# A change to a kernel

A Trainium2 kernel in Tile for eight cores. Each change is traced through the code before it is run; then its result is given, and at the end why.

## The inputs

From the reference program:

~~~python
kernel_name = 'mk_hybrid_d1_jaxref_r4_dce767'
_drawn_inputs = setup_float32
def setup_float32(seed: int=0):
    np.random.seed(seed)
    _w = jnp.asarray
    def _L0_attn_a_setup():
        import jax, jax.numpy as jnp
        import numpy as np
        B, L, D, H = (8, 1024, 256, 16)
        DK = D // H
        key = jax.random.key(0)
        x = jax.random.normal(key, (B, L, D), dtype=jnp.float32)
        return {'x': x}
    _L0_attn_a_in = _L0_attn_a_setup()
    def _L0_attn_b_setup():
        import jax, jax.numpy as jnp
        import numpy as np
        import math
        B, T, C = (4, 512, 256)
        H, DQK, DV = (16, 64, 64)
        key = jax.random.key(0)
        k1, k2, k3, k4, k5 = jax.random.split(key, 5)
        x_q = jax.random.normal(k1, (B, T, C), dtype=jnp.float32)
        w_q = jax.random.normal(k2, (H, DQK, C), dtype=jnp.float32) / math.sqrt(C)
        w_k = jax.random.normal(k3, (H, DQK, C), dtype=jnp.float32) / math.sqrt(C)
        w_v = jax.random.normal(k4, (H, DV, C), dtype=jnp.float32) / math.sqrt(C)
        w_o = jax.random.normal(k5, (DV * H, C), dtype=jnp.float32) / math.sqrt(C)
        return {'x_q': x_q, 'w_q': w_q, 'w_k': w_k, 'w_v': w_v, 'w_o': w_o}
    _L0_attn_b_in = _L0_attn_b_setup()
    def _L0_ffn_setup():
        import jax, jax.numpy as jnp
        import numpy as np
        NUM_EXPERTS = 8
        EXPERT_CAPACITY = 2.0
        DIM = 256
        HIDDEN_DIM = 1024
        key = jax.random.key(0)
        k_x, k_g, k_w1, k_w2 = jax.random.split(key, 4)
        n, t, d, f, e = (8, 256, DIM, HIDDEN_DIM, NUM_EXPERTS)
        x = jax.random.normal(k_x, (n, t, d), dtype=jnp.float32)
        gate_w = jax.random.normal(k_g, (e, d), dtype=jnp.float32) * 0.02
        w1 = jax.random.normal(k_w1, (e, d, f), dtype=jnp.float32) * 0.02
        w2 = jax.random.normal(k_w2, (e, f, d), dtype=jnp.float32) * 0.02
        return {'x': x, 'gate_w': gate_w, 'w1': w1, 'w2': w2}
    _L0_ffn_in = _L0_ffn_setup()
    _d = {'L0_attn_a_x': _L0_attn_a_in['x'], 'L0_attn_b_w_q': _L0_attn_b_in['w_q'], 'L0_attn_b_w_k': _L0_attn_b_in['w_k'], 'L0_attn_b_w_v': _L0_attn_b_in['w_v'], 'L0_attn_b_w_o': _L0_attn_b_in['w_o'], 'L0_ffn_gate_w': _L0_ffn_in['gate_w'], 'L0_ffn_w1': _L0_ffn_in['w1'], 'L0_ffn_w2': _L0_ffn_in['w2']}
    _x0 = _d['L0_attn_a_x']
    _d['L0_attn_a_x'] = jax.random.normal(jax.random.fold_in(jax.random.key(0), 1), (4, 1024, 256), dtype=_x0.dtype)
    del _x0
    return _d
def setup_float32(seed=0):
    import zlib
    import numpy as np
    out = dict(_drawn_inputs(seed))
    spreads = {}
    factors = {}
    for name, (base, spread) in spreads.items():
        noise = np.random.default_rng([zlib.crc32(name.encode()), seed]).standard_normal(out[name].shape)
        drawn = base * np.exp(spread * noise) if base else spread * noise
        out[name] = jnp.asarray(drawn.astype(out[name].dtype))
    for name, factor in factors.items():
        out[name] = (out[name] * factor).astype(out[name].dtype)
    return out
def setup_inputs():
    return {k: jnp.asarray(v).astype(jnp.bfloat16) for k, v in setup_float32(0).items()}
~~~

## The kernel

This version passes the check below. Parts that the changes do not touch are left out, as marked.

~~~python
import numpy as np
from concourse import bass, mybir, masks
import concourse.tile as tile
from concourse.libnrt import (
    PhysicalAddress,
    get_dma_mask_from_physical,
    logical_to_physical_core_id,
)
F32 = mybir.dt.float32
BF16 = mybir.dt.bfloat16
F16 = mybir.dt.float16
U16 = mybir.dt.uint16
I32 = mybir.dt.int32
ALU = mybir.AluOpType
ACTF = mybir.ActivationFunctionType
AX = mybir.AxisListType
POOL = mybir.EngineType.Pool
PI = float(np.pi)
GROUPS = [list(range(8))]
K = 256
NT = 8
NG = 16
ROUNDS = 5
def input_shard_spec():
    b = ("core_a", "core_b")
    return {
        "L0_attn_a_x": (b, None, None),
        "L0_attn_b_w_q": ("hbm", None, None),
        "L0_attn_b_w_k": ("hbm", None, None),
        "L0_attn_b_w_v": ("hbm", None, None),
        "L0_attn_b_w_o": ("hbm", None),
        "L0_ffn_w1": ("hbm", None, None),
        "L0_ffn_w2": ("hbm", None, None),
    }
def phys_of(logical, node_id_4):
    return logical_to_physical_core_id(logical, node_id_4 & 1, trn_type="TRN2")
class Kern:
    def __init__(self, tc, ins, outs):
        self.tc, self.nc, self.ins, self.out = tc, tc.nc, ins, outs[0]
        self.turn = 0
    def send(self, transfers_of, dsts, srcs, count, expected_ns=None):
        tc = self.tc
        with tc.collective(replica_groups=GROUPS, shared_outs=dsts, sems=1, alternate_barrier_sems=True) as cc:
# ... lines 44 to 70 left out
            if not callable(count):
                cc.wait_inc(cc.sems[0], count, acquire=dsts, expected_ns=expected_ns)
    def rsqrt(self, out, var, n):
        nc = self.nc
        v = self.sm.tile([128, n], F32, name="rs_v")
        nc.vector.tensor_scalar(out=v[:], in0=var, scalar1=1e-5, scalar2=None, op0=ALU.add)
        nc.gpsimd.tensor_tensor(out=out, in0=v[:], in1=self.mhalf[:, 0:n], op=ALU.pow)
    def norm_state(self):
        return (
            self.sm.tile([128, NT, 6], F32, name="ln_st"), self.sm.tile([128, NT, 2], F32, name="ln_mv"),
            self.sm.tile([128, NT], F32, name="ln_rstd"), self.sm.tile([128, NT], F32, name="ln_nb"),
        )
    def norm_stats(self, L, blk, blocks):
        nc = self.nc
        st, mv, rstd, _ = L
        lo, hi = blocks[0], blocks[-1] + 1
        for b in blocks:
            nc.vector.bn_stats(out=st[:, b, :], in_=blk(b))
            nc.vector.bn_aggr(out=mv[:, b, :], in_=st[:, b, :])
        self.rsqrt(rstd[:, lo:hi], mv[:, lo:hi, 1], hi - lo)
# ... lines 91 to 108 left out
    def norm_chunk(self, L, blk, xn, blocks):
        self.norm_stats(L, blk, blocks[0:2])
        self.norm_apply(L, blk, xn, blocks[0:2], True)
        self.norm_stats(L, blk, blocks[2:4])
        self.norm_apply(L, blk, xn, blocks[2:4], False)
    def transpose_chunk(self, xn, blocks, dst):
        nc = self.nc
        runs = [[0, 4]] if blocks[3] - blocks[0] == 3 else [[0, 2], [2, 4]]
        for c in range(2):
            ps = self.psum.tile([128, 1024], BF16, name="ps_xt", tag="two", bufs=2)
            for j, b in enumerate(blocks):
                nc.tensor.transpose(ps[:, j * 128 : j * 128 + 128], xn[:, b, c * 128 : c * 128 + 128], self.ident[:])
            for lo, hi in runs:
                (nc.vector.tensor_copy if c == 0 else nc.scalar.copy)(
                    dst(c, blocks[lo], blocks[hi - 1] + 1), ps[:, lo * 128 : hi * 128]
                )
    def ps1(self, name, dtype=F32, tag=None):
        if tag is None:
            self.turn ^= 1
            tag = "ab"[self.turn]
        return self.psum.tile([128, 512] if dtype == F32 else [128, 1024], dtype, name=name, tag=tag, bufs=2)
    def ps2(self, name, shape):
        return self.psum.tile(shape, F32, name=name, tag="two", bufs=2)
    def setup(self):
        nc, ins = self.nc, self.ins
        cp = self.const
        self.x = cp.tile([128, NT, 256], BF16, name="x")
# ... lines 136 to 144 left out
        self.gw = cp.tile([8, 256], BF16, name="gw")
        nc.sync.dma_start(out=self.gw[0:4, :], in_=gw[bass.ds(half_sp * 4, 4), :])
        nc.sync.dma_start(out=self.gw[4:8, :], in_=gw[bass.ds(4 - half_sp * 4, 4), :])
        self.ident = cp.tile([128, 128], BF16, name="ident")
        masks.make_identity(nc, self.ident[:])
        self.ones = cp.tile([128, 128], BF16, name="ones")
        nc.vector.memset(self.ones[:], 1.0)
        self.mhalf = cp.tile([128, NT], F32, name="mhalf")
        nc.vector.memset(self.mhalf[:], -0.5)
        self.upper = cp.tile([128, 128], BF16, name="upper")
# ... lines 155 to 158 left out
        it = cp.tile([128, 16], I32, name="iota_i")
        nc.gpsimd.iota(it[:], pattern=[[1, 16]], base=0, channel_multiplier=0)
        self.iota16 = cp.tile([128, 16], F16, name="iota16")
        nc.vector.tensor_copy(self.iota16[:], it[:, 0:16])
        ip = cp.tile([128, 12], I32, name="iota_p")
# ... lines 164 to 166 left out
        self.tok2 = cp.tile([128, NT], F16, name="tok2")
        nc.vector.tensor_copy(self.tok2[:], ip[:, 0:8])
        self.pidx = cp.tile([128, 2], F32, name="pidx")
        nc.vector.tensor_copy(self.pidx[:], ip[:, 8:10])
        iq = cp.tile([16, 128], I32, name="iota_q")
        nc.gpsimd.iota(iq[:].rearrange("m (a k) -> m a k", k=16), pattern=[[0, 8], [1, 16]], base=0, channel_multiplier=0)
        self.rep = cp.tile([16, 128], F16, name="rep")
        nc.vector.tensor_tensor(out=self.rep[:], in0=iq[:], in1=ip[0:16, 10:11].to_broadcast([16, 128]), op=ALU.is_equal)
        nc.vector.tensor_scalar(out=ip[:, 11:12], in0=ip[:, 10:11], scalar1=4, scalar2=None, op0=ALU.arith_shift_right)
        self.sel8 = cp.tile([128, 8], F32, name="sel8")
        nc.vector.tensor_tensor(out=self.sel8[:], in0=it[:, 0:8], in1=ip[:, 11:12].to_broadcast([128, 8]), op=ALU.is_equal)
        nc.vector.tensor_scalar(out=self.sel8[:], in0=self.sel8[:], scalar1=1.0 / 1024, scalar2=None, op0=ALU.mult)
        self.head2 = cp.tile([128, 128], BF16, name="head2")
# ... lines 180 to 182 left out
        self.grid0 = cp.tile([128, 4, NG], F32, name="grid0")
# ... lines 184 to 187 left out
        same = cp.tile([64, 4, NG], F32, name="same")
        first = cp.tile([64, 1], F32, name="first")
        pk = cp.tile([64, 2], I32, name="pk")
        ek = cp.tile([64, 4, NG], I32, name="ek")
# ... lines 192 to 198 left out
        self.wsel = cp.tile([64, ROUNDS, 4, NG], BF16, name="wsel")
        row = cp.tile([64, 4, NG], F32, name="selrow")
# ... lines 201 to 208 left out
        self.gT = cp.tile([128, 2, 8], BF16, name="gT")
        ps = self.ps1("ps_g", BF16)
# ... lines 211 to 213 left out
    def load_weights(self, after):
        nc, ins, cp = self.nc, self.ins, self.const
        self.wraw = self.act.tile([128, 3, 4, 256], BF16, name="wraw", tag="P")
        self.wo = cp.tile([128, 4, 256], BF16, name="wo")
        self.w1 = cp.tile([128, 4, 2, 1024], BF16, name="w1")
        self.w2 = cp.tile([128, 4, 8, 256], BF16, name="w2")
        q = nc.sync
        def load(dst, first, src):
            nc.gpsimd.tensor_copy(first, after)
            q.dma_start(out=dst, in_=src)
# ... lines 224 to 232 left out
    def transpose_weights(self):
        nc, cp = self.nc, self.const
        self.wT = cp.tile([128, 3, 2, 512], BF16, name="wT")
        for i in range(3):
            ps = self.ps1("ps_w", BF16)
            for c in range(2):
                for a in range(4):
                    nc.tensor.transpose(
                        ps[:, c * 512 + a * 128 : c * 512 + a * 128 + 128],
                        self.wraw[:, i, a, c * 128 : c * 128 + 128], self.ident[:],
                    )
            nc.scalar.copy(self.wT[:, i].rearrange("p c f -> p (c f)"), ps[:])
    def stage_a(self):
        nc, tc = self.nc, self.tc
        x = self.x
        L = self.norm_state()
        _, mv, rstd, _ = L
        xblk = lambda b: x[:, b, :]
        xn = self.act.tile([128, NT, 256], BF16, name="xn_a", tag="xn", bufs=2)
        hs = self.sm.tile([128, 4, 8, 16], F32, name="hs", bufs=1)
# ... lines 253 to 258 left out
        mp = self.sm.tile([128, 4, 16], F32, name="mp")
        nc.vector.scalar_tensor_tensor(
            out=mp[:], in0=mv[:, 0:4, 0:1].to_broadcast([128, 4, 16]), scalar=-16.0, in1=hs[:, :, 0, :], op0=ALU.mult, op1=ALU.add
        )
        nc.vector.scalar_tensor_tensor(
            out=mp[:], in0=mp[:], scalar=1.0 / 64, in1=rstd[:, 0:4].unsqueeze(2).to_broadcast([128, 4, 16]),
            op0=ALU.mult, op1=ALU.mult,
        )
        mall = self.const.tile([128, 8, 64], F32, name="mall")
# ... lines 268 to 277 left out
        m2 = self.sm.tile([128, 2, 2, 64], F32, name="m2")
        nc.vector.tensor_tensor(out=m2[:], in0=mav[:, 0:2], in1=mav[:, 2:4], op=ALU.add)
        mb = self.sm.tile([128, 2, 64], BF16, name="mb")
        for q in range(2):
            sl = bass.ds(self.half_dve if q == 0 else self.other_dve, 1)
            nc.vector.tensor_tensor(out=mb[:, q : q + 1, :], in0=m2[:, 0, sl, :], in1=m2[:, 1, sl, :], op=ALU.add)
        self.load_weights(mall[:, 0, 0:1])
        mT = self.act.tile([16, 8, 128], BF16, name="mT")
        for q in range(2):
            ps = self.ps1("ps_m", BF16)
            for b in range(4):
                nc.tensor.transpose(ps[0:16, b * 128 : b * 128 + 128], mb[:, q, b * 16 : b * 16 + 16], self.ident[:])
            nc.vector.tensor_copy(mT[:, q * 4 : q * 4 + 4, :].rearrange("k b t -> k (b t)"), ps[0:16, 0:512])
        ab = self.act.tile([128, 4, 1024], BF16, name="ab", tag="b8a")
        s2 = self.act.tile([128, 4, 1024], BF16, name="s2", tag="b8b")
        nm = self.sm.tile([128, 2, 4], F32, name="nm")
        for i in range(4):
            ps = self.ps2("ps_ang", [128, 1024])
            for h in range(2):
# ... lines 297 to 299 left out
                )
            nc.vector.tensor_scalar(out=ab[:, i, :], in0=ps[:], scalar1=PI, scalar2=-PI, op0=ALU.min, op1=ALU.max)
            nc.scalar.activation(out=ab[:, i, :], in_=ab[:, i, :], func=ACTF.Sin, scale=0.5)
        for i in range(4):
            nc.vector.tensor_tensor_reduce(
                out=s2[:, i, :], in0=ab[:, i, :], in1=ab[:, i, :], scale=1.0, scalar=0.0, op0=ALU.mult, op1=ALU.max,
                accum_out=nm[:, 0, i : i + 1],
            )
            nc.vector.tensor_scalar(
                out=nm[:, 1, i : i + 1], in0=nm[:, 0, i : i + 1], scalar1=-1.0, scalar2=None, op0=ALU.mult
            )
        es = self.sm.tile([128, 4], F32, name="es")
        ri = self.sm.tile([128, 4], F32, name="ri")
        eT = self.act.tile([128, 8, 512], BF16, name="eT", tag="b8c")
        for i in range(4):
# ... lines 315 to 317 left out
            )
            nc.vector.reciprocal(ri[:, i : i + 1], es[:, i : i + 1])
        x1 = [self.act.tile([128, 2, 2, 256], BF16, name="x1_%d" % q) for q in range(2)]
        blk = lambda b: x1[b % 4 // 2][:, b // 4, b % 2, :]
        for q in range(2):
            x1o = self.act.tile([128, 2, 256], BF16, name="x1o_%d" % q)
            for i in (2 * q, 2 * q + 1):
                ps = self.ps1("ps_eT", BF16)
                for j in range(NT):
                    nc.tensor.transpose(ps[:, j * 128 : j * 128 + 128], ab[:, i, j * 128 : j * 128 + 128], self.ident[:])
                nc.vector.tensor_copy(
                    eT[:, :, i * 128 : i * 128 + 128], ps[:].rearrange("p (j t) -> p j t", j=8)
                )
                po = self.ps1("ps_o")
                for j in range(NT):
                    nc.tensor.matmul(
                        po[:, 0:256], lhsT=eT[:, j, i * 128 : i * 128 + 128], rhs=xn[:, j, :], start=j == 0, stop=j == NT - 1
                    )
                nc.vector.scalar_tensor_tensor(
                    out=x1o[:, i % 2, :], in0=po[:, 0:256], scalar=ri[:, i : i + 1], in1=x[:, i, :], op0=ALU.mult, op1=ALU.add
                )
            def plan(rank, q=q, x1o=x1o):
                dst = x1[q][:, rank % 2]
                return [(rank, dst, x1o[:]), (rank ^ 1, dst, x1o[:])]
# ... lines 342 to 345 left out
    def accs(self, tag):
        return [self.ps1("ps_acc%d" % i, tag=tag) for i in range(2)]
    def merge(self, acc, blocks, xr):
        nc = self.nc
        yb = self.act.tile([128, 4, 256], BF16, name="m_yb", tag="m_yb", bufs=2)
        yp = self.act.tile([128, 4, 256], BF16, name="m_yp", tag="m_yp", bufs=2)
        for i, copy in enumerate((nc.scalar.copy, nc.vector.tensor_copy)):
            copy(yb[:, 2 * i : 2 * i + 2, :].rearrange("p b d -> p (b d)"), acc[i][:])
        def add(src):
            for j in range(4):
                o = j % 2 * 256
                nc.tensor.matmul(
                    acc[j // 2][:, o : o + 256], lhsT=self.ident[:], rhs=src(j), start=False, stop=True,
                    skip_group_check=True,
                )
        add(lambda j: xr(blocks[j]))
        self.send(lambda r: [(r ^ 1, yp[:], yb[:])], [yp[:]], [yb[:]], 16, expected_ns=2000)
        add(lambda j: yp[:, j, :])
        def blk(b):
            j = b - blocks[0]
            return acc[j // 2][:, j % 2 * 256 : j % 2 * 256 + 256]
        return blk
    def normed(self, source, dst, name):
        nc = self.nc
        L = self.norm_state()
        xn = self.act.tile([128, NT, 256], BF16, name="xn_" + name, tag="xn", bufs=2)
        xb = self.act.tile([128, NT, 256], BF16, name="xb_" + name, tag="xb", bufs=2)
        xr = None
        for blocks, blk, acc in source:
            self.norm_chunk(L, blk, xn, blocks)
            self.transpose_chunk(xn, blocks, dst)
            if acc is None:
                xr = blk
            else:
                for i, copy in enumerate((nc.scalar.copy, nc.vector.tensor_copy)):
                    b = blocks[2 * i]
                    copy(xb[:, b : b + 2, :].rearrange("p b d -> p (b d)"), acc[i][:])
        return xr or (lambda b: xb[:, b, :])
    def ffn(self, source, lay, chunk_done=None):
        nc = self.nc
        xt = self.act.tile([128, 1024, 2], BF16, name="xt2", tag="xt")
        xr = self.normed(source, lambda c, lo, hi: xt[:, lo * 128 : hi * 128, c], "f%d" % lay)
        ps = self.ps1("ps_sc")
        for b in range(NT):
            for c in range(2):
                nc.tensor.matmul(
                    ps[:, b * 8 : b * 8 + 8], lhsT=xt[:, b * 128 : b * 128 + 128, c], rhs=self.gT[:, c, :],
                    start=c == 0, stop=c == 1,
                )
        sc = ps[:, 0:64].rearrange("p (b e) -> p b e", e=8)
        mx = self.sm.tile([128, NT], F32, name="g_mx")
        d = self.sm.tile([128, NT, 8], F32, name="g_d")
        sm = self.sm.tile([128, NT], F32, name="g_sm")
        p = self.sm.tile([128, NT, 4], F32, name="g_p")
        nc.vector.tensor_reduce(out=mx[:], in_=sc, axis=AX.X, op=ALU.max)
        nc.vector.tensor_tensor(out=d[:], in0=sc, in1=mx[:].unsqueeze(2).to_broadcast([128, NT, 8]), op=ALU.subtract)
        nc.scalar.activation(out=d[:], in_=d[:], func=ACTF.Exp)
        nc.vector.tensor_reduce(out=sm[:], in_=d[:], axis=AX.X, op=ALU.add)
        nc.vector.reciprocal(sm[:], sm[:])
        nc.vector.tensor_tensor(
            out=p[:], in0=d[:, :, 0:4], in1=sm[:].unsqueeze(2).to_broadcast([128, NT, 4]), op=ALU.mult
        )
        pk = self.sm.tile([128, NT, 4], F32, name="g_pk")
        nc.gpsimd.tensor_scalar(out=pk[:], in0=p[:], scalar1=1024.0, scalar2=None, op0=ALU.mult)
        mk = self.sm.tile([128, NT, 4, NG], BF16, name="s_mk")
        pbc = p[:].unsqueeze(3).to_broadcast([128, NT, 4, NG])
        pth = self.ps1("ps_thr", tag="a")
        thr = self.grid0[:]
        for r in range(ROUNDS):
            nc.vector.tensor_tensor(out=mk[:], in0=pbc, in1=thr.unsqueeze(1).to_broadcast([128, NT, 4, NG]), op=ALU.is_ge)
            pc = self.ps1("ps_cnt", tag="b")
            for b in range(NT):
                nc.tensor.matmul(
# ... lines 419 to 421 left out
            ge = self.sm.tile([64, 1], BF16, name="s_ge")
            nc.vector.tensor_scalar(out=ge[:], in0=pc[0:64, 0:1], scalar1=K - 0.5, scalar2=None, op0=ALU.is_ge)
            nc.tensor.matmul(
                pth[:, 0:64], lhsT=ge[:].to_broadcast([64, 128]), rhs=self.wsel[:, r].rearrange("p e k -> p (e k)"),
                start=r == 0, stop=True, skip_group_check=True,
            )
            thr = pth[:, 0:64].rearrange("p (e k) -> p e k", k=NG)
        lo = thr[:, :, 0]
        m8 = self.sm.tile([128, NT, 8], BF16, name="s_m8")
        bc = lambda a: a.unsqueeze(1).to_broadcast([128, NT, 4])
        nc.vector.scalar_tensor_tensor(
            out=m8[:, :, 0:4], in0=p[:], scalar=-float(NG) ** -ROUNDS, in1=bc(lo), op0=ALU.add, op1=ALU.is_ge
        )
        nc.vector.tensor_tensor(out=m8[:, :, 4:8], in0=p[:], in1=bc(lo), op=ALU.is_ge)
        nc.vector.tensor_tensor(out=m8[:, :, 4:8], in0=m8[:, :, 4:8], in1=m8[:, :, 0:4], op=ALU.subtract)
        pcs = self.ps1("ps_cs")
        m8f = m8[:].rearrange("p b e -> p (b e)")
        nc.tensor.matmul(pcs[:, 0:64], lhsT=self.upper[:], rhs=m8f, start=True, stop=False, skip_group_check=True)
        for s in range(1, NT):
# ... lines 441 to 443 left out
            )
        png = self.ps1("ps_ng")
        for b in range(NT):
            nc.tensor.matmul(png[:, 0:4], lhsT=self.ones[:], rhs=m8[:, b, 0:4], start=b == 0, stop=b == NT - 1)
        R = self.sm.tile([128, 4], F32, name="s_R")
        nc.vector.tensor_scalar(out=R[:], in0=png[:, 0:4], scalar1=-1.0, scalar2=float(K), op0=ALU.mult, op1=ALU.add)
        cs = pcs[:, 0:64].rearrange("p (b e) -> p b e", e=8)
        sl = self.sm.tile([128, NT, 4], F32, name="s_sl")
        kp = self.sm.tile([128, NT, 4], F32, name="s_kp")
        slb = self.sm.tile([128, NT, 4], BF16, name="s_slb")
        si = self.sm.tile([128, 3, NT, 4], I32, name="s_si")
        nc.vector.tensor_tensor(out=kp[:], in0=cs[:, :, 4:8], in1=bc(R[:]), op=ALU.is_le)
        nc.vector.tensor_tensor(out=sl[:], in0=cs[:, :, 4:8], in1=bc(R[:]), op=ALU.min)
        nc.vector.tensor_tensor(out=kp[:], in0=kp[:], in1=m8[:, :, 4:8], op=ALU.mult)
        nc.vector.tensor_tensor(out=sl[:], in0=sl[:], in1=cs[:, :, 0:4], op=ALU.add)
        nc.vector.tensor_tensor(out=kp[:], in0=kp[:], in1=m8[:, :, 0:4], op=ALU.add)
        nc.vector.tensor_tensor(out=slb[:], in0=sl[:], in1=kp[:], op=ALU.mult)
        nc.vector.tensor_scalar(out=si[:, 0], in0=slb[:], scalar1=-1.0, scalar2=None, op0=ALU.add)
        nc.vector.tensor_scalar(out=si[:, 1], in0=si[:, 0], scalar1=4, scalar2=None, op0=ALU.arith_shift_right)
        nc.vector.tensor_scalar(out=si[:, 2], in0=si[:, 0], scalar1=15, scalar2=None, op0=ALU.bitwise_and)
        A = self.sm.tile([128, NT, 4, 16], F16, name="s_A", bufs=1)
        B = self.sm.tile([128, NT, 4, 16], F16, name="s_B", bufs=1)
        BV = self.sm.tile([128, 2, NT, 4, 16], F16, name="s_BV", bufs=1)
        idx = self.sm.tile([128, 4, 16], U16, name="s_idx", bufs=1)
        ix16 = self.sm.tile([16, 4, 64], F16, name="s_ix16")
        xin = self.act.tile([128, 4 * K, 2], BF16, name="xin", tag="xin")
        GT = self.act.tile([128, 4, 2, 1024], BF16, name="GT", tag="GT")
        gs = self.sm.tile([128, 4, 2], F32, name="s_gs")
        gst = self.sm.tile([128, 4, 2, 8], F32, name="s_gst")
        i16 = self.iota16[:].unsqueeze(1).to_broadcast([128, NT * 2, 16]).rearrange("p (b e) k -> p b e k", e=2)
        def rows(e):
            pr = self.ps2("ps_row", [128, 1024])
            for b in range(NT):
                nc.tensor.matmul(
                    pr[:, b * 128 : b * 128 + 128], lhsT=slb[:, b, e : e + 1].to_broadcast([128, 128]),
                    rhs=self.ident[:], start=True, stop=True,
                )
            if e >= 2:
                return pr
            row = self.act.tile([128, 1024], BF16, name="row", tag="row", bufs=2)
            nc.scalar.copy(row[:], pr[:])
            return row
        def combine(e, row):
            for h in range(2):
                nc.vector.tensor_scalar(
                    out=GT[:, e, h, :], in0=row[:], scalar1=self.pidx[:, h : h + 1], scalar2=None, op0=ALU.is_equal
                )
        def onehot(dst, k, q):
            es = slice(2 * q, 2 * q + 2)
            nc.vector.tensor_tensor(
                out=dst[:, :, es], in0=si[:, k, :, es].unsqueeze(3).to_broadcast([128, NT, 2, 16]), in1=i16, op=ALU.is_equal
            )
        def tokens(q):
            es = slice(2 * q, 2 * q + 2)
            nc.vector.tensor_tensor(
                out=BV[:, 0, :, es], in0=B[:, :, es],
                in1=self.tok2[:].unsqueeze(2).unsqueeze(3).to_broadcast([128, NT, 2, 16]), op=ALU.mult,
            )
        def weights(q):
            es = slice(2 * q, 2 * q + 2)
            nc.gpsimd.tensor_tensor(
                out=BV[:, 1, :, es], in0=pk[:, :, es].unsqueeze(3).to_broadcast([128, NT, 2, 16]), in1=B[:, :, es],
                op=ALU.mult,
            )
        def slots_mm(k, q):
            po = self.ps1("ps_ix")
            for e in (2 * q, 2 * q + 1):
                for b in range(NT):
                    nc.tensor.matmul(
                        po[0:16, e * 16 : e * 16 + 16], lhsT=A[:, b, e, :], rhs=BV[:, k, b, e, :],
                        start=b == 0, stop=b == NT - 1,
                    )
            return po
        def slots_16(k, q, po):
            c = slice(q * 32, q * 32 + 32)
            nc.vector.tensor_copy(ix16[:, 2 * k + q, c], po[0:16, c])
        def slots_rep(k, q):
            pr = self.ps1("ps_ixr")
            nc.tensor.matmul(
                pr[:, 0:32], lhsT=self.rep[:], rhs=ix16[:, 2 * k + q, q * 32 : q * 32 + 32], start=True, stop=True
            )
            return pr
        def gather(q, pr):
            ix = idx[:, 2 * q : 2 * q + 2, :].rearrange("p e j -> p (e j)")
            nc.vector.tensor_copy(ix, pr[:, 0:32])
            nc.gpsimd.indirect_copy(xin[:, 2 * q * K : 2 * (q + 1) * K, :], xt[:], ix, True)
        def slot_weights(q, pr):
            g = gst[:, 2 * q : 2 * q + 2]
            nc.vector.tensor_tensor(
                out=g, in0=pr[:, 0:32].rearrange("p (e h j) -> p e h j", e=2, h=2),
                in1=self.sel8[:].unsqueeze(1).unsqueeze(2).to_broadcast([128, 2, 2, 8]), op=ALU.mult,
            )
            nc.vector.tensor_reduce(out=gs[:, 2 * q : 2 * q + 2, :], in_=g, axis=AX.X, op=ALU.add)
        h2 = self.act.tile([128, 4, 2, 256], BF16, name="h2", tag="h2")
        hTs = {}
        def up(e):
            hT = hTs[e] = self.act.tile([128, 8, K], BF16, name="hT", tag="hT", bufs=2)
            for f2 in range(4):
                ps = self.ps1("ps_h")
                for f in (2 * f2, 2 * f2 + 1):
                    for c in range(2):
# ... lines 545 to 551 left out
        def down(e):
            hT = hTs[e]
            for s in range(2):
                ps = self.ps1("ps_h2")
                for f in range(8):
                    nc.tensor.matmul(
                        ps[:, 0:256], lhsT=hT[:, f, s * 128 : s * 128 + 128], rhs=self.w2[:, e, f, :],
                        start=f == 0, stop=f == 7,
                    )
                nc.vector.tensor_scalar(
                    out=h2[:, e, s, :], in0=ps[:, 0:256], scalar1=gs[:, e, s : s + 1], scalar2=None, op0=ALU.mult
                )
        with self.tc.manual_schedule(engines={mybir.EngineType.PE, mybir.EngineType.DVE}):
# ... lines 565 to 589 left out
            slot_weights(1, pr)
            combine(0, r0)
            combine(1, r1)
            up(0)
            r2 = rows(2)
            up(1)
            r3 = rows(3)
            down(0)
            combine(2, r2)
            up(2)
            down(1)
            combine(3, r3)
            up(3)
            down(2)
            down(3)
        def scatter(b, out, first):
            for e in range(4):
                for s in range(2):
                    nc.tensor.matmul(
                        out, lhsT=GT[:, e, s, b * 128 : b * 128 + 128], rhs=h2[:, e, s, :],
                        start=first and e == 0 and s == 0, stop=e == 3 and s == 1, skip_group_check=True,
                    )
        if chunk_done is None:
# ... lines 613 to 620 left out
        yb = self.act.tile([128, NT, 256], BF16, name="yb", tag="b8c")
        xy = self.act.tile([128, NT, 256], F32, name="xy", tag="b8a")
        for b2 in range(4):
            ps = self.ps1("ps_y")
            for j in range(2):
                scatter(2 * b2 + j, ps[:, j * 256 : j * 256 + 256], j == 0)
            nc.scalar.copy(yb[:, 2 * b2 : 2 * b2 + 2, :].rearrange("p b d -> p (b d)"), ps[:])
            for j in range(2):
                nc.vector.tensor_tensor(
                    out=xy[:, 2 * b2 + j, :], in0=ps[:, j * 256 : j * 256 + 256], in1=xr(2 * b2 + j), op=ALU.add
                )
            if b2 % 2:
                chunk_done(b2 // 2, yb, xy)
    def attention(self, source):
        nc = self.nc
        EN = mybir.EngineType
        xt = self.act.tile([128, 2, 1024], BF16, name="xt", tag="xt")
        xr = self.normed(source, lambda c, lo, hi: xt[:, c, lo * 128 : hi * 128], "b")
        qT = self.act.tile([128, 4, 1024], BF16, name="qT", tag="b8a")
        kT = self.act.tile([128, 4, 1024], BF16, name="kT", tag="b8b")
        v = self.act.tile([128, NT, 8, 65], BF16, name="v", tag="G")
        nc.gpsimd.memset(v[:, :, :, 64:65], 1.0)
        y = self.act.tile([128, NT, 512], BF16, name="y_at", tag="b8c")
        yT = self.act.tile([128, 4, 1024], BF16, name="yT_at", tag="GT")
        esc = self.sm.tile([128, 4], F32, name="a_esc", bufs=1)
        rcs = self.sm.tile([128, 16, 4], F32, name="a_rcs", bufs=1)
        sqs = {}
        def qk_chunk(a, i, h, tag="b"):
            ps = self.ps1("ps_qk", tag=tag)
            for c in range(2):
                nc.tensor.matmul(
                    ps[:], lhsT=self.wT[:, i, c, a * 128 : a * 128 + 128], rhs=xt[:, c, h * 512 : h * 512 + 512],
                    start=c == 0, stop=c == 1,
                )
            t = (kT if i else qT)[:, a, h * 512 : h * 512 + 512]
            if a not in sqs:
                sqs[a] = self.act.tile([128, 2, 1024], BF16, name="sq", tag="sq", bufs=1)
            sq = sqs[a][:, i, h * 512 : h * 512 + 512]
            return ps, t, sq
        def qk_step(a, i, h):
            ps, t, sq = qk_chunk(a, i, h)
            nc.vector.tensor_copy(t, ps[:])
            nc.gpsimd.tensor_tensor(out=sq, in0=t, in1=t, op=ALU.mult)
        oks = {}
        def norms(a):
            pn = self.ps1("ps_n", tag="b")
            hsel = self.head2[:].rearrange("p (u k) -> p u k", k=64)[:, :, 0]
            for b in range(NT):
                for i in range(2):
                    nc.tensor.matmul(
                        pn[:, 2 * b : 2 * b + 2], lhsT=sqs[a][:, i, b * 128 : b * 128 + 128], rhs=hsel,
                        start=i == 0, stop=i == 1,
                    )
            nm = self.sm.tile([128, 1], F32, name="a_nm")
            ok = oks[a] = self.sm.tile([128, 1], BF16, name="a_ok")
            nc.vector.tensor_reduce(out=nm[:], in_=pn[:, 0:16], axis=AX.X, op=ALU.max)
            nc.vector.tensor_scalar(out=ok[:], in0=nm[:], scalar1=480.0, scalar2=None, op0=ALU.is_le)
        def count(a):
            pc = self.ps1("ps_c", tag="b")
            nc.tensor.matmul(pc[:, 0:1], lhsT=self.ones[:], rhs=oks[a][:], start=True, stop=True)
            nc.vector.tensor_scalar(
                out=esc[:, a : a + 1], in0=pc[:, 0:1], scalar1=127.5, scalar2=0.125, op0=ALU.is_ge, op1=ALU.mult
            )
        def values(b, tag, copy):
            ps = self.ps1("ps_v", tag=tag)
            for c in range(2):
                nc.tensor.matmul(
                    ps[:], lhsT=xt[:, c, b * 128 : b * 128 + 128], rhs=self.wT[:, 2, c, :], start=c == 0, stop=c == 1
                )
            copy(v[:, b, :, 0:64], ps[:].rearrange("p (h d) -> p h d", h=8))
        steps = []
        for hp in range(4):
            for th, groups in ((1, ([4], [5, 7], [6], [0], [1], [2], [3])), (0, ([0], [1, 3], [2]))):
                for n, g in enumerate(groups):
                    steps.append((hp, th, g, n == 0, n == len(groups) - 1))
        N, PER = len(steps), len(steps) // 4
        span = lambda th, sb: (max(sb * 128, th * 512), min(512, th * 512 + 512 - sb * 128))
        Es, pys = {}, {}
        def scores(i):
            hp, th, g, _, _ = steps[i]
            ps = self.ps2("ps_s", [128, 2, 512])
            E = Es[i] = self.act.tile([128, 2, 512], BF16, name="E", tag="E", bufs=6)
            o = 0
            for sb in g:
                t0, w = span(th, sb)
                for u in range(2):
                    r = slice(u * 64, u * 64 + 64)
                    nc.tensor.matmul(
                        ps[:, u, o : o + w], lhsT=kT[r, hp, sb * 128 : sb * 128 + 128], rhs=qT[r, hp, t0 : t0 + w],
                        start=True, stop=True,
                    )
                o += w
            nc.scalar.activation(out=E[:, :, 0:o], in_=ps[:, :, 0:o], func=ACTF.Exp, scale=esc[:, hp : hp + 1])
        def mask(i):
            hp, th, g, _, _ = steps[i]
            o = 0
            for sb in g:
                if sb >= 4 * th:
                    nc.vector.tensor_tensor(
                        out=Es[i][:, :, o : o + 128], in0=Es[i][:, :, o : o + 128],
                        in1=self.upper[:].unsqueeze(1).to_broadcast([128, 2, 128]), op=ALU.mult,
                    )
                o += span(th, sb)[1]
        def combine(i):
            hp, th, g, first, last = steps[i]
            if first:
                pys[hp, th] = [self.ps1("ps_ya", tag="a"), self.ps1("ps_yb", tag="a")]
            py, E = pys[hp, th], Es.pop(i)
            for u in range(2):
                o = 0
                for n, sb in enumerate(g):
                    t0, w = span(th, sb)
                    tb0 = t0 // 128
                    for tb in range(tb0, tb0 + w // 128):
                        c, e = (tb - 4 * th) * 65, o + tb * 128 - t0
                        nc.tensor.matmul(
                            py[u][:, c : c + 65], lhsT=E[:, u, e : e + 128], rhs=v[:, sb, hp * 2 + u, :],
                            start=first and n == 0 and tb == tb0, stop=last, skip_group_check=True,
                        )
                    o += w
            if last:
                for u in range(2):
                    self.normalise(y, rcs, py[u], th, hp * 2 + u)
        def flag():
            okm = self.sm.tile([128, 1], BF16, name="a_okm")
            oki = self.sm.tile([1, 1], I32, name="a_oki")
            nc.vector.tensor_reduce(out=okm[:], in_=esc[:], axis=AX.X, op=ALU.min)
            ps = self.ps1("ps_ok", tag="b")
            nc.tensor.matmul(ps[0:1, 0:1], lhsT=okm[:], rhs=self.ones[:, 0:1], start=True, stop=True)
            nc.vector.tensor_scalar(out=oki[:], in0=ps[0:1, 0:1], scalar1=8.0, scalar2=None, op0=ALU.mult)
            return oki
        work = {}
        turn = lambda th, a: lambda: self.y_transposed(th, a, y, yT)
        put = lambda hp, j, f: work.setdefault(hp * PER + j, []).append(f)
        for b in range(4):
            put(0, b // 2, lambda b=b: values(b, "b", nc.vector.tensor_copy))
        for hp in range(3):
            late = 2 if hp == 0 else 0
            for n, (i, h) in enumerate(((1, 1), (0, 1), (1, 0), (0, 0))):
                put(hp, n + late, lambda a=hp + 1, i=i, h=h: qk_step(a, i, h))
            put(hp, 8 if late else 7, lambda a=hp + 1: norms(a))
            put(hp, 9 if late else 8, lambda a=hp + 1: count(a))
            put(hp + 1, 0, turn(1, hp))
            put(hp + 1, 4, turn(0, hp))
        state = {}
        put(3, 1, lambda: state.update(oki=flag()))
        with self.tc.manual_schedule(engines={EN.PE, EN.DVE, EN.Activation}):
            warm = self.sm.tile([128, 1], F32, name="a_warm")
            nc.scalar.activation(out=warm[:], in_=xt[:, 0, 0:1], func=ACTF.Exp, scale=0.0)
            ch = [qk_chunk(0, i, h, tag) for i, h, tag in ((1, 1, "a"), (0, 1, "a"), (1, 0, "b"), (0, 0, "b"))]
            for n in (0, 2):
                for m in (n, n + 1):
                    if m % 2:
                        nc.scalar.activation(out=ch[m][2], in_=ch[m][0][:], func=ACTF.Square)
                    nc.vector.tensor_copy(ch[m][1], ch[m][0][:])
                nc.scalar.activation(out=ch[n][2], in_=ch[n][0][:], func=ACTF.Square)
            values(4, "a", nc.scalar.copy)
            values(5, "a", nc.scalar.copy)
            norms(0)
            values(6, "a", nc.scalar.copy)
            count(0)
            values(7, "a", nc.scalar.copy)
            for i in range(N + 2):
                if i < N:
                    scores(i)
                for f in work.get(i, ()):
                    f()
                if i == N + 1:
                    self.y_transposed(1, 3, y, yT)
                if i >= 2:
                    combine(i - 2)
                if 1 <= i <= N:
                    mask(i - 1)
            self.y_transposed(0, 3, y, yT)
        n_ok = nc.values_load(
            state["oki"][:], engines=(EN.PE, EN.Activation, EN.DVE, EN.Pool, EN.SP), min_val=0, max_val=128,
        )
        with self.tc.If(n_ok < 128):
            self.exact_attention(qT, kT, v, yT)
        for th in (1, 0):
            acc = self.accs("ab"[th])
            for j in range(4):
                b, o = 4 * th + j, j % 2 * 256
                for a in range(4):
                    nc.tensor.matmul(
                        acc[j // 2][:, o : o + 256], lhsT=yT[:, a, b * 128 : b * 128 + 128], rhs=self.wo[:, a, :],
                        start=j % 2 == 0 and a == 0, stop=a == 3, skip_group_check=True,
                    )
            blocks = list(range(4 * th, 4 * th + 4))
            yield blocks, self.merge(acc, blocks, xr), acc
    def normalise(self, y, rcs, ps, th, h):
        nc = self.nc
        pv = ps[:, 0:260].rearrange("p (b d) -> p b d", d=65)
        rc = rcs[:, th * 8 + h, :]
        nc.vector.reciprocal(rc, pv[:, :, 64])
        nc.vector.tensor_tensor(
            out=y[:, 4 * th : 4 * th + 4, h * 64 : h * 64 + 64], in0=pv[:, :, 0:64],
            in1=rc.unsqueeze(2).to_broadcast([128, 4, 64]), op=ALU.mult,
        )
    def y_transposed(self, th, a, y, yT):
        nc = self.nc
        ps = self.ps1("ps_yT", BF16, tag="b")
        for b in range(4):
            nc.tensor.transpose(ps[:, b * 128 : b * 128 + 128], y[:, 4 * th + b, a * 128 : a * 128 + 128], self.ident[:])
        nc.vector.tensor_copy(yT[:, a, th * 512 : th * 512 + 512], ps[:, 0:512])
    def exact_attention(self, qT, kT, v, yT):
        nc, tc = self.nc, self.tc
        qf, yTf = (t[:].rearrange("p a t -> p (a t)") for t in (qT, yT))
        vf = v[:].rearrange("p b h d -> p b (h d)")
        it = self.act.tile([128, 1024], I32, name="it_x", tag="xn", bufs=2)
        col = self.act.tile([128, 1024], F32, name="col_x", tag="P")
        tok = self.sm.tile([128, NT], F32, name="x_tok")
        nc.gpsimd.iota(it[:], pattern=[[1, 1024]], base=0, channel_multiplier=0)
        nc.vector.tensor_copy(col[:], it[:])
        nc.vector.tensor_scalar(out=tok[:], in0=self.tok2[:], scalar1=0.5, scalar2=None, op0=ALU.mult)
        kx = self.act.tile([128, 1, 1024], BF16, name="k_x", tag="sq", bufs=1)
        vx = self.act.tile([128, NT, 2, 65], BF16, name="v_x", tag="xb", bufs=2)
        qx = self.sm.tile([128, 128], BF16, name="q_x")
        tx = self.sm.tile([128, 1], F32, name="t_x")
        yx = self.sm.tile([128, 128], BF16, name="y_x")
        mx = self.sm.tile([128, 2], F32, name="x_mx")
        with tc.For_i(0, 4) as hp:
            nc.vector.tensor_copy(kx[:], kT[:, bass.ds(hp, 1), :])
            nc.vector.tensor_copy(vx[:].rearrange("p b u d -> p b (u d)"), vf[:, :, bass.ds(hp * 130, 130)])
            with tc.For_i(0, NT) as tb:
                nc.vector.tensor_copy(qx[:], qf[:, bass.ds(hp * 1024 + tb * 128, 128)])
                nc.vector.tensor_copy(tx[:], tok[:, bass.ds(tb, 1)])
                for u in range(2):
# ... lines 849 to 852 left out
                    S = self.act.tile([128, 1024], F32, name="S_x", tag="xn", bufs=2)
                    nc.vector.tensor_scalar(
                        out=S[:], in0=col[:], scalar1=tx[:], scalar2=-1e30, op0=ALU.is_gt, op1=ALU.mult
                    )
                    nc.vector.tensor_tensor(out=S[:], in0=S[:], in1=ps[:], op=ALU.add)
                    nc.vector.tensor_reduce(out=mx[:, u : u + 1], in_=S[:], axis=AX.X, op=ALU.max)
                    nc.vector.tensor_scalar(
                        out=mx[:, u : u + 1], in0=mx[:, u : u + 1], scalar1=-0.125, scalar2=None, op0=ALU.mult
                    )
                    E = self.act.tile([128, 1024], BF16, name="E_x", tag="E", bufs=6)
                    nc.scalar.activation(out=E[:], in_=S[:], func=ACTF.Exp, scale=0.125, bias=mx[:, u : u + 1])
                    pt = self.ps1("ps_xt", BF16, tag="b")
                    for s in range(NT):
                        nc.tensor.transpose(pt[:, s * 128 : s * 128 + 128], E[:, s * 128 : s * 128 + 128], self.ident[:])
                    ET = self.act.tile([128, 1024], BF16, name="ET_x", tag="E", bufs=6)
                    nc.vector.tensor_copy(ET[:], pt[:])
                    py = self.ps1("ps_xy", tag="a")
                    for s in range(NT):
                        nc.tensor.matmul(
                            py[:, 0:65], lhsT=ET[:, s * 128 : s * 128 + 128], rhs=vx[:, s, u, :],
                            start=s == 0, stop=s == NT - 1,
                        )
                    rc = self.sm.tile([128, 1], F32, name="x_rc")
                    nc.vector.reciprocal(rc[:], py[:, 64:65])
                    nc.vector.tensor_scalar(
                        out=yx[:, u * 64 : u * 64 + 64], in0=py[:, 0:64], scalar1=rc[:], scalar2=None, op0=ALU.mult
                    )
                pt = self.ps1("ps_xyT", BF16, tag="b")
                nc.tensor.transpose(pt[:, 0:128], yx[:], self.ident[:])
                nc.vector.tensor_copy(yTf[:, bass.ds(hp * 1024 + tb * 128, 128)], pt[:, 0:128])
    def finish_chunk(self, c, yb, xy):
        nc = self.nc
        yp = self.act.tile([128, 2, 256], BF16, name="yp_f", tag="yp_f", bufs=2)
        fo = self.act.tile([128, 2, 256], BF16, name="fo", tag="fo", bufs=2)
        fin = self.act.tile([128, 8, 2, 256], BF16, name="fin", tag="G" if c else "P")
        b0 = 4 * c
        def plan(rank):
            h = (rank ^ 1) % 2
            return [(rank ^ 1, yp[:], yb[:, b0 + 2 * h : b0 + 2 * h + 2, :])]
# ... lines 892 to 895 left out
        self.send(
            lambda r: [(0, fin[:, r], fo[:])], [fin[:]], [fo[:]], lambda r: 96 if r == 0 else 0
        )
        ov = self.out.rearrange("n (c h b p) d -> p c n h b d", p=128, h=2, c=2)
# ... lines 900 to 915 left out
def kernel(tc, ins, outs):
    Kern(tc, ins, outs).run()
~~~

## The check

Each version is built for the chip and then run in the instruction-level simulator with its race detector on. The run must end, and the outputs must be finite and agree with the reference within bounds. A version can fail by a data race, a semaphore race, a deadlock, NaN or inf, wrong values, a read of memory that it has not written, or a refusal by the build. The simulator fills memory that was never written with NaN and refuses most reads of bytes that still belong to an earlier tile. Tile gives a tile its slot at its first write; tiles of one tag take their slots in the order in which the code first writes them, while other ready work may be reordered; a deadlock over slots is found when the kernel is built. The race detector takes semaphore waits and drains, with what follows from them, as order. Queue order serves between TensorE's matmuls and transposes, except in the row-tile case below; on another engine it does not order a compute instruction's write after an earlier compute instruction's read, whatever the distance. It also counts as data races, when nothing orders them, two engines on one PSUM bank and 32-partition quadrant, reads included; two matmuls from different row tiles of one tiling mode into one bank and quadrant; and two Pool instructions in which different Q7 cores both read or both write the same 16 partitions, the cores being counted from each operand's start partition. A wait on an engine's compute instruction covers its earlier compute instructions. Most reads of SBUF or PSUM bytes last written under another tensor's name are refused, padding included.

## Change 1, to the kernel above

~~~diff
--- before.py
+++ after.py
@@ -643,7 +643,6 @@
         y = self.act.tile([128, NT, 512], BF16, name="y_at", tag="b8c")
         yT = self.act.tile([128, 4, 1024], BF16, name="yT_at", tag="GT")
         esc = self.sm.tile([128, 4], F32, name="a_esc", bufs=1)
-        rcs = self.sm.tile([128, 16, 4], F32, name="a_rcs", bufs=1)
         sqs = {}
         def qk_chunk(a, i, h, tag="b"):
             ps = self.ps1("ps_qk", tag=tag)
@@ -657,10 +656,21 @@
                 sqs[a] = self.act.tile([128, 2, 1024], BF16, name="sq", tag="sq", bufs=1)
             sq = sqs[a][:, i, h * 512 : h * 512 + 512]
             return ps, t, sq
-        def qk_step(a, i, h):
-            ps, t, sq = qk_chunk(a, i, h)
-            nc.vector.tensor_copy(t, ps[:])
-            nc.gpsimd.tensor_tensor(out=sq, in0=t, in1=t, op=ALU.mult)
+        held = {}
+        def qk_half(a, i, h, c):
+            if c == 0:
+                held[0] = self.ps1("ps_qk", tag="b")
+            ps = held[0]
+            nc.tensor.matmul(
+                ps[:], lhsT=self.wT[:, i, c, a * 128 : a * 128 + 128], rhs=xt[:, c, h * 512 : h * 512 + 512],
+                start=c == 0, stop=c == 1,
+            )
+            if c == 1:
+                if a not in sqs:
+                    sqs[a] = self.act.tile([128, 2, 1024], BF16, name="sq", tag="sq", bufs=1)
+                t = (kT if i else qT)[:, a, h * 512 : h * 512 + 512]
+                nc.vector.tensor_copy(t, ps[:])
+                nc.gpsimd.tensor_tensor(out=sqs[a][:, i, h * 512 : h * 512 + 512], in0=t, in1=t, op=ALU.mult)
         oks = {}
         def norms(a):
             pn = self.ps1("ps_n", tag="b")
@@ -739,8 +749,7 @@
                         )
                     o += w
             if last:
-                for u in range(2):
-                    self.normalise(y, rcs, py[u], th, hp * 2 + u)
+                self.normalise(y, py, th, hp)
         def flag():
             okm = self.sm.tile([128, 1], BF16, name="a_okm")
             oki = self.sm.tile([1, 1], I32, name="a_oki")
@@ -754,14 +763,18 @@
         put = lambda hp, j, f: work.setdefault(hp * PER + j, []).append(f)
         for b in range(4):
             put(0, b // 2, lambda b=b: values(b, "b", nc.vector.tensor_copy))
-        for hp in range(3):
-            late = 2 if hp == 0 else 0
-            for n, (i, h) in enumerate(((1, 1), (0, 1), (1, 0), (0, 0))):
-                put(hp, n + late, lambda a=hp + 1, i=i, h=h: qk_step(a, i, h))
-            put(hp, 8 if late else 7, lambda a=hp + 1: norms(a))
-            put(hp, 9 if late else 8, lambda a=hp + 1: count(a))
-            put(hp + 1, 0, turn(1, hp))
-            put(hp + 1, 4, turn(0, hp))
+        slots = (
+            [2, 2, 3, 3, 4, 4, 5, 5], [6, 7, 8, 9, 10, 11, 12, 13], [14, 15, 16, 17, 18, 19, 20, 21],
+        )
+        tests = (8, 16, 24)
+        for a in range(1, 4):
+            halves = [(i, h, c) for i, h in ((1, 1), (0, 1), (1, 0), (0, 0)) for c in range(2)]
+            for n, (i, h, c) in zip(slots[a - 1], halves):
+                put(0, n, lambda a=a, i=i, h=h, c=c: qk_half(a, i, h, c))
+            put(0, tests[a - 1], lambda a=a: norms(a))
+            put(0, tests[a - 1] + 1, lambda a=a: count(a))
+            put(a, 0, turn(1, a - 1))
+            put(a, 3, turn(0, a - 1))
         state = {}
         put(3, 1, lambda: state.update(oki=flag()))
         with self.tc.manual_schedule(engines={EN.PE, EN.DVE, EN.Activation}):
@@ -780,15 +793,25 @@
             values(6, "a", nc.scalar.copy)
             count(0)
             values(7, "a", nc.scalar.copy)
-            for i in range(N + 2):
+            when, busy = {}, {}
+            for k in range(N):
+                at = max(k + 2, when.get(k - 1, 0))
+                if steps[k][3] and k:
+                    at = max(at, when[k - 1] + 2)
+                while busy.get(at, 0) == 2:
+                    at += 1
+                when[k] = at
+                busy[at] = busy.get(at, 0) + 1
+            for i in range(when[N - 1] + 1):
                 if i < N:
                     scores(i)
                 for f in work.get(i, ()):
                     f()
                 if i == N + 1:
                     self.y_transposed(1, 3, y, yT)
-                if i >= 2:
-                    combine(i - 2)
+                for k in range(N):
+                    if when[k] == i:
+                        combine(k)
                 if 1 <= i <= N:
                     mask(i - 1)
             self.y_transposed(0, 3, y, yT)
@@ -808,15 +831,18 @@
                     )
             blocks = list(range(4 * th, 4 * th + 4))
             yield blocks, self.merge(acc, blocks, xr), acc
-    def normalise(self, y, rcs, ps, th, h):
-        nc = self.nc
-        pv = ps[:, 0:260].rearrange("p (b d) -> p b d", d=65)
-        rc = rcs[:, th * 8 + h, :]
-        nc.vector.reciprocal(rc, pv[:, :, 64])
-        nc.vector.tensor_tensor(
-            out=y[:, 4 * th : 4 * th + 4, h * 64 : h * 64 + 64], in0=pv[:, :, 0:64],
-            in1=rc.unsqueeze(2).to_broadcast([128, 4, 64]), op=ALU.mult,
-        )
+    def normalise(self, y, py, th, hp):
+        nc = self.nc
+        pvs = [p[:, 0:260].rearrange("p (b d) -> p b d", d=65) for p in py]
+        rcs = [self.sm.tile([128, 4], F32, name="a_rc%d" % u) for u in range(2)]
+        for pv, rc in zip(pvs, rcs):
+            nc.vector.reciprocal(rc[:], pv[:, :, 64])
+        for u, (pv, rc) in enumerate(zip(pvs, rcs)):
+            h = hp * 2 + u
+            nc.vector.tensor_tensor(
+                out=y[:, 4 * th : 4 * th + 4, h * 64 : h * 64 + 64], in0=pv[:, :, 0:64],
+                in1=rc[:].unsqueeze(2).to_broadcast([128, 4, 64]), op=ALU.mult,
+            )
     def y_transposed(self, th, a, y, yT):
         nc = self.nc
         ps = self.ps1("ps_yT", BF16, tag="b")
~~~

### Trace

1. The hunks in order.
 - `rcs` ([128,16,4] F32, 256 B per partition) is dropped.
 - `qk_step` becomes `qk_half(a,i,h,c)`: one matmul per call, with the PSUM tile (tag "b", bufs 2) kept in `held[0]` between calls. `sqs[a]` (tag "sq", bufs 1) is requested in the c==1 half.
 - The end of `combine` calls `normalise(y, py, th, hp)`.
 - The `work` table is rebuilt from `slots` and `tests`, and `turn(0,·)` moves from j=4 to j=3.
 - `combine` is placed by a computed table `when`, at most two per trip.
 - `normalise` handles both heads with new tiles `a_rc0`, `a_rc1` from `self.sm`.

2. The step table. Each hp has 7 groups for th=1 and 3 for th=0, so PER=10 and N=40. `steps[k][3]` is true at k%10 = 0 and 7.
 - Running the `when` loop: k=0→2, 1→3, …, 6→8. k=7 is first: max(9, 8+2)=10. k=8: max(10,10)=10, so busy[10]=2. k=9→11. k=10 is first: max(12,13)=13. k=11→13, k=12→14, …, 16→18, 17→20, 18→20, 19→21, 20→23.
 - The pattern repeats by ten: 30→33, 36→38, 37→40, 38→40, 39→41. The main loop is range(42), the same length as before, so `if i == N + 1` (i=41) still occurs.

3. Is any E combined before its mask? `mask(i - 1)` puts mask k on trip k+1, after that trip's combines, and `when[k]` is at least k+2. `Es.pop` therefore follows the mask's lookup, and the DVE write precedes the PE read in Tile's tracking. Every k has exactly one trip, in increasing order.

4. Do the E slots (bufs 6) suffice? On trip 10 `scores(10)` writes E10 while E7, E8, E9 are still held, so four are live. On trip 13, E10 to E13 are live, again four. A slot wanted by `scores(i)` needs combine(i-6), issued on PE by trip i-3. No cycle arises.

5. Tag "a" holds exactly one pair. `combine(7)` on trip 10 takes both banks; their earlier readers are the DVE instructions of `normalise` after combine(6) on trip 8. `combine(10)` on trip 13 needs the `normalise` of trip 11. The readers are always issued before the new writers, on queues that do not depend on those writers. `start=first and n == 0 and tb == tb0` still clears each bank once, and PE order within a pair is kept, so the later columns overwrite on clear bits and accumulation proceeds as before.

6. Are y columns complete when transposed? `turn(1,a-1)` runs on trip 10a; the th=1 half of hp a-1 ends at when = 10(a-1)+8. `turn(0,a-1)` runs on trip 10a+3; the th=0 half ends on trip 10a+1. For hp 3, y_transposed(1,3) on trip 41 follows trip 38, and y_transposed(0,3) follows the loop, hence combine(39). All `y` reads come after their writes.

7. Are q, k and esc ready? For a=1 the halves sit on trips 2,2,3,3,4,4,5,5, norms on 8, count on 9, and `scores(10)` reads them. For a=2: trips 6 to 13, norms 16, count 17, scores(20). For a=3: 14 to 21, 24, 25, scores(30). `flag()` on trip 31 reads all four `esc` columns after count(3). The order (1,1),(0,1),(1,0),(0,0) covers both halves of `kT` and `qT`.

8. The held PSUM tile across other "b" tiles.
 - Trip 8's list is norms(1), then qk_half(2,0,1,0): `pn` takes one slot and the held tile the other. Trip 9 is count(1), then the c=1 half: `pc` needs `pn`'s slot, released by the DVE reduce issued on trip 8.
 - On trip 13 `turn(0,0)` precedes the c=1 half that trip 12 opened: the transpose takes the second slot while the first stays held. Trips 16 and 17 repeat 8 and 9.
 - On trip 20 `turn(1,1)` precedes a c=0 half, and trip 21 closes it. At most one foreign tile is open beside the held one, so two slots do.
 - `held[0]` is never overwritten between c=0 and c=1, because halves run in pairs in order.

9. Could the matmul between the halves clear the open group's bits? The intervening starts are in tag "two", tag "a", or the other "b" slot. As the Trainium skill's PSUM page states, `first_mm` clears only the bank holding its output, so the c=1 half accumulates correctly. Both halves use 128 rows, so no differing row tiles meet in that bank.

10. Tag "sq" with one slot. The first write to `sqs[2]` is the Pool multiply on trip 7, in the code before `norms(1)` reads `sqs[1]` on trip 8. Does this lose data or lock?
 - The release of `sqs[1]` depends on all its accessors, the trip-8 matmuls included, so the Pool write waits for them and no early overwrite happens.
 - What does norms(1) need? `sqs[1]`, written by Pool instructions ahead of the waiting one; a "b" slot, freed by the DVE `tensor_copy(t, ps[:])` of trip 5, which does not read `sqs`; and PE's earlier work, none of which reads `sqs[2]`.
 - Pool is not among the engines of `manual_schedule` and has no other loop work that trips up to 8 need. The chain Pool → PE norms(1) has no return edge.
 - For a=3, the first write on trip 15 waits for norms(2) on 16, which needs the Pool writes of trips 7 to 13. The same shape, open-ended.
 - norms(2) comes three trips after its last half, and reads only `sqs[2]` under its own name. `k_x` takes the slot after norms(3).

11. New `normalise`. `a_rc0` and `a_rc1` are [128,4] F32 in SBUF, written by `reciprocal` before the multiply reads them, on DVE. The Trainium skill warns that DVE's drain does not make a same-engine read after write safe; Tile's tracked dependency supplies the wait. Each multiply has one PSUM input, the other being in SBUF, which is legal. Both reciprocals follow the `last` matmuls of both banks. Per-u indices h=hp*2+u are unchanged. Reuse of a slot waits for an earlier DVE read already in queue order, whatever the unseen default of `sm`. Space: 256 B go and two small tiles come.

12. Other users: the printed `exact_attention` has its own `rc` and calls neither removed helper; its left-out lines, and those of `run`, cannot be judged.

13. Weighing: no fault has been found. The riskiest new access is the Pool write of `sqs[2]`, issued in code ahead of norms(1) on a one-slot tag; the release that depends on every accessor, and a `norms(1)` that needs nothing from that write, close it. The forecast is a pass, with a slot deadlock at build as the residual risk.

Verdict before the run: it passes the check (chance of passing: 82 in 100).

### Result

The version passed the check.

## Why change 1 passed

A near version was refused by the build:

~~~text
AssertionError: tensor_tensor: in0 and in1 cannot both be in PSUM; an instruction reads at most one non-scalar input from PSUM (copy one to SBUF first)
~~~

From that version to this one:

~~~diff
--- before.py
+++ after.py
@@ -750,6 +750,5 @@
                     o += w
             if last:
-                for u in range(2):
-                    self.normalise(y, py[u], th, hp * 2 + u)
+                self.normalise(y, py, th, hp)
         def flag():
             okm = self.sm.tile([128, 1], BF16, name="a_okm")
@@ -833,11 +832,16 @@
             blocks = list(range(4 * th, 4 * th + 4))
             yield blocks, self.merge(acc, blocks, xr), acc
-    def normalise(self, y, ps, th, h):
-        nc = self.nc
-        pv = ps[:, 0:260].rearrange("p (b d) -> p b d", d=65)
-        nc.vector.tensor_tensor(
-            out=y[:, 4 * th : 4 * th + 4, h * 64 : h * 64 + 64], in0=pv[:, :, 0:64],
-            in1=pv[:, :, 64:65].to_broadcast([128, 4, 64]), op=ALU.divide,
-        )
+    def normalise(self, y, py, th, hp):
+        nc = self.nc
+        pvs = [p[:, 0:260].rearrange("p (b d) -> p b d", d=65) for p in py]
+        rcs = [self.sm.tile([128, 4], F32, name="a_rc%d" % u) for u in range(2)]
+        for pv, rc in zip(pvs, rcs):
+            nc.vector.reciprocal(rc[:], pv[:, :, 64])
+        for u, (pv, rc) in enumerate(zip(pvs, rcs)):
+            h = hp * 2 + u
+            nc.vector.tensor_tensor(
+                out=y[:, 4 * th : 4 * th + 4, h * 64 : h * 64 + 64], in0=pv[:, :, 0:64],
+                in1=rc[:].unsqueeze(2).to_broadcast([128, 4, 64]), op=ALU.mult,
+            )
     def y_transposed(self, th, a, y, yT):
         nc = self.nc
~~~

The change rewrites how a head's attention output is divided by its row sum, and both factors lie in one PSUM tile: columns 0 to 63 of each 65-wide group, and column 64. The deciding rule, in the message and on the Trainium skill's PSUM page, is that a VectorE instruction takes at most one tensor input from PSUM; that page says trn2 reads a second as zeros without an error.

The near version broke it. Its `tensor_tensor` had `in0=pv[:, :, 0:64]` and `in1=pv[:, :, 64:65].to_broadcast([128, 4, 64])`, two views of one PSUM tile, with `op=ALU.divide`; the message names exactly in0 and in1. In the passing version `nc.vector.reciprocal(rc[:], pv[:, :, 64])` reads PSUM alone and writes the tile `a_rc0` or `a_rc1`. The product then takes `in1=rc[:].unsqueeze(2).to_broadcast([128, 4, 64])`, so only `in0` is PSUM. The kernel before the change did the same through `rcs`.

The re-timed schedule also holds. The first Pool write of `sqs[2]`, on trip 7, waits for the slot until norms(1) on trip 8 has read `sqs[1]`, and norms(1) needs nothing from that write. Each combine falls at least two trips after its scores, so its mask comes first.

The trace in hindsight. The forecast was right. Step 11 met the near version's fault directly: "Each multiply has one PSUM input, the other being in SBUF". Step 10 settled the doubt kept as the residual risk, the one-slot "sq" tag, and the pass confirms that the build finds no cycle there. Recounted: k=7 and k=8 both fall on trip 10, k=10 on trip 13, k=39 on trip 41; at most four `E` tiles are live against six slots; norms(2) on trip 16 is three trips after the last half on 13. Step 12 left the unprinted lines of `exact_attention` and `run` open, and step 11 the default of `sm`; the pass shows no fault there under the check.

To carry over. When a normalisation of matmul output is rewritten, check that each VectorE instruction has at most one tensor input in PSUM, two views of one tile counting as two. When work on a one-slot tag is re-timed, check that the earlier tile's last reader needs nothing from the new tile's first write.
